# Third MLP product: float32r hi/lo splitting of one 128-row contraction chunk, with Scalar and Pool producing the parts and the Pool tick reordered

A Trainium2 kernel in raw Bass, reviewed for correctness before it was run.

## The reference

~~~python
import numpy as np
import jax
import jax.numpy as jnp
def _softmax(x, axis=-1):
    return jax.nn.softmax(x, axis=axis)
def _gelu(x):
    return jax.nn.gelu(x, approximate=True)
def _silu(x):
    return jax.nn.silu(x)
def _sigmoid(x):
    return jax.nn.sigmoid(x)
def _layernorm(x, axis=-1, eps=1e-05):
    m = jnp.mean(x, axis=axis, keepdims=True)
    v = jnp.var(x, axis=axis, keepdims=True)
    return (x - m) / jnp.sqrt(v + eps)
def _scatter_add(tgt, idx, src, axis=0):
    return tgt.at[idx].add(src)
def _segment_sum(src, seg, n):
    return jax.ops.segment_sum(src, seg, n)
kernel_name = 'mk_gnn_preln_d2_gnn_r64_d87d3c'
def setup_inputs(seed: int=0):
    np.random.seed(seed)
    _w = jnp.asarray
    def _rec_inputs():
        import jax
        import jax.numpy as jnp
        _gk = jax.random.key(seed)
        x = -0.0003713 + 1 * jax.random.normal(jax.random.fold_in(_gk, 1), (100000, 128), jnp.float32)
        src = jax.random.randint(jax.random.fold_in(_gk, 2), (25000,), 0, 100000, jnp.int32)
        dst = jnp.minimum((100000 * jax.random.uniform(jax.random.fold_in(_gk, 3), (25000,)) ** 2.0).astype(jnp.int32), 99999)
        _o = jnp.argsort(dst, stable=True)
        src = src[_o]
        dst = dst[_o]
        edge_attr_64 = 0.000189758 + 1.00013 * jax.random.normal(jax.random.fold_in(_gk, 13), (25000, 64), jnp.float32)
        return (x, src, dst, edge_attr_64)
    x, src, dst, edge_attr_64 = _rec_inputs()
    def _L0_gnn_setup():
        import jax, jax.numpy as jnp
        import numpy as np
        N_NODES = 100000
        N_EDGES = 12500
        F_IN = 128
        def _seg_mean(vals, idx, deg, n):
            s = jax.ops.segment_sum(vals, idx, num_segments=n)
            return s / jnp.maximum(deg, 1.0)[:, None]
        key = jax.random.key(seed)
        ks = jax.random.split(key, 8)
        feat = jax.random.normal(ks[0], (N_NODES, F_IN), dtype=jnp.float32)
        src = jax.random.randint(ks[1], (N_EDGES,), 0, N_NODES, dtype=jnp.int32)
        dst = jax.random.randint(ks[2], (N_EDGES,), 0, N_NODES, dtype=jnp.int32)
        scale1 = 1.0 / np.sqrt(3 * F_IN)
        W1 = jax.random.normal(ks[3], (3 * F_IN, F_IN), dtype=jnp.float32) * scale1
        b1 = jax.random.normal(ks[4], (F_IN,), dtype=jnp.float32) * scale1
        W2 = jax.random.normal(ks[5], (3 * F_IN, F_IN), dtype=jnp.float32) * scale1
        b2 = jax.random.normal(ks[6], (F_IN,), dtype=jnp.float32) * scale1
        return {'feat': feat, 'src': src, 'dst': dst, 'W1': W1, 'b1': b1, 'W2': W2, 'b2': b2}
    _L0_gnn_all = _L0_gnn_setup()
    _L0_gnn_in = {k: v for k, v in _L0_gnn_all.items() if k in ('W1', 'b1', 'W2', 'b2')}
    del _L0_gnn_all
    def _L1_gnn_setup():
        import jax, jax.numpy as jnp
        import numpy as np
        N_NODES = 50000
        N_EDGES = 12500
        N_GRAPHS = 64
        NEG_SLOPE = 0.01
        def leaky_relu(x):
            return jnp.where(x >= 0, x, NEG_SLOPE * x)
        key = jax.random.key(seed)
        ks = jax.random.split(key, 10)
        x = jax.random.normal(ks[0], (N_NODES, 128), dtype=jnp.float32)
        edge_index = jax.random.randint(ks[1], (2, N_EDGES), 0, N_NODES, dtype=jnp.int64)
        edge_attr = jax.random.normal(ks[2], (N_EDGES, 64), dtype=jnp.float32)
        u = jax.random.normal(ks[3], (N_GRAPHS, 64), dtype=jnp.float32)
        batch = jnp.sort(jax.random.randint(ks[4], (N_NODES,), 0, N_GRAPHS, dtype=jnp.int64))
        s1 = 1.0 / np.sqrt(256)
        w1 = jax.random.uniform(ks[5], (256, 256), jnp.float32, -s1, s1)
        b1 = jnp.zeros((256,), jnp.float32)
        w2 = jax.random.uniform(ks[6], (256, 256), jnp.float32, -s1, s1)
        b2 = jnp.zeros((256,), jnp.float32)
        w3 = jax.random.uniform(ks[7], (256, 128), jnp.float32, -s1, s1)
        b3 = jnp.zeros((128,), jnp.float32)
        return {'x': x, 'edge_index': edge_index, 'edge_attr': edge_attr, 'u': u, 'batch': batch, 'w1': w1, 'b1': b1, 'w2': w2, 'b2': b2, 'w3': w3, 'b3': b3}
    _L1_gnn_all = _L1_gnn_setup()
    _L1_gnn_in = {k: v for k, v in _L1_gnn_all.items() if k in ('u', 'w1', 'b1', 'w2', 'b2', 'w3', 'b3')}
    del _L1_gnn_all
    return {'x': x, 'src': src, 'dst': dst, 'edge_attr_64': edge_attr_64, 'L0_gnn_W1': _L0_gnn_in['W1'], 'L0_gnn_b1': _L0_gnn_in['b1'], 'L0_gnn_W2': _L0_gnn_in['W2'], 'L0_gnn_b2': _L0_gnn_in['b2'], 'L1_gnn_u': _L1_gnn_in['u'], 'L1_gnn_w1': _L1_gnn_in['w1'], 'L1_gnn_b1': _L1_gnn_in['b1'], 'L1_gnn_w2': _L1_gnn_in['w2'], 'L1_gnn_b2': _L1_gnn_in['b2'], 'L1_gnn_w3': _L1_gnn_in['w3'], 'L1_gnn_b3': _L1_gnn_in['b3']}
def reference(x, src, dst, edge_attr_64, L0_gnn_W1, L0_gnn_b1, L0_gnn_W2, L0_gnn_b2, L1_gnn_u, L1_gnn_w1, L1_gnn_b1, L1_gnn_w2, L1_gnn_b2, L1_gnn_w3, L1_gnn_b3):
    import jax
    import jax.numpy as jnp
    def _L0_gnn_ref(feat, src, dst, W1, b1, W2, b2):
        import jax, jax.numpy as jnp
        import numpy as np
        N_NODES = 100000
        N_EDGES = 12500
        F_IN = 128
        def _seg_mean(vals, idx, deg, n):
            s = jax.ops.segment_sum(vals, idx, num_segments=n)
            return s / jnp.maximum(deg, 1.0)[:, None]
        n = feat.shape[0]
        ones = jnp.ones((src.shape[0],), dtype=feat.dtype)
        deg_in = jax.ops.segment_sum(ones, dst, num_segments=n)
        deg_out = jax.ops.segment_sum(ones, src, num_segments=n)
        def layer(h, W, b, act):
            fwd_neigh = _seg_mean(h[src], dst, deg_in, n)
            bwd_neigh = _seg_mean(h[dst], src, deg_out, n)
            out = jnp.concatenate([h, fwd_neigh, bwd_neigh], axis=1) @ W + b
            return act(out)
        h = layer(feat, W1, b1, jax.nn.relu)
        h = layer(h, W2, b2, lambda x: x)
        return h
    def _L1_gnn_ref(x, edge_index, edge_attr, u, batch, w1, b1, w2, b2, w3, b3):
        import jax, jax.numpy as jnp
        import numpy as np
        N_NODES = 50000
        N_EDGES = 12500
        N_GRAPHS = 64
        NEG_SLOPE = 0.01
        def leaky_relu(x):
            return jnp.where(x >= 0, x, NEG_SLOPE * x)
        col = edge_index[1]
        agg = jax.ops.segment_sum(edge_attr, col, num_segments=x.shape[0])
        h = jnp.concatenate([x, agg, u[batch]], axis=1)
        h = leaky_relu(h @ w1 + b1)
        h = leaky_relu(h @ w2 + b2)
        return h @ w3 + b3
    edge_index = jnp.stack([src, dst])
    batch0 = jnp.zeros((100000,), jnp.int32)
    h = jnp.maximum(_layernorm(x, axis=-1), 0.0)
    x = x + _L0_gnn_ref(h, src, dst, L0_gnn_W1, L0_gnn_b1, L0_gnn_W2, L0_gnn_b2)
    h = jnp.maximum(_layernorm(x, axis=-1), 0.0)
    x = x + _L1_gnn_ref(h, edge_index, edge_attr_64, L1_gnn_u, batch0, L1_gnn_w1, L1_gnn_b1, L1_gnn_w2, L1_gnn_b2, L1_gnn_w3, L1_gnn_b3)
    return x
_drawn_inputs = setup_inputs
def setup_inputs(seed=0):
    import zlib
    import numpy as np
    out = dict(_drawn_inputs(seed))
    spreads = {'L1_gnn_b1': (0.0, 0.564), 'L1_gnn_b2': (0.0, 0.1), 'L1_gnn_b3': (0.0, 0.1)}
    factors = {'edge_attr_64': 2.998}
    for name, (base, spread) in spreads.items():
        noise = np.random.default_rng([zlib.crc32(name.encode()), seed]).standard_normal(out[name].shape)
        drawn = base * np.exp(spread * noise) if base else spread * noise
        out[name] = jnp.asarray(drawn.astype(out[name].dtype))
    for name, factor in factors.items():
        out[name] = (out[name] * factor).astype(out[name].dtype)
    return out
~~~

## The kernel before

This version passed the check below.

Parts that the change does not touch are left out, as marked.

~~~python
from contextlib import ExitStack
import concourse.bass as bass
from concourse import mybir
ALU = mybir.AluOpType
ACT = mybir.ActivationFunctionType
F32 = mybir.dt.float32
F32R = mybir.dt.float32r
BF16 = mybir.dt.bfloat16
F16 = mybir.dt.float16
I32 = mybir.dt.int32
P = 128
EPS = 1e-5
SLOPE = 0.01
def gnn_kernel(nc, x, src, dst, edge_attr, W1, b1, W2, b2, u, w1, b1m, w2, b2m, w3, b3, out):
    N, F = x.shape
    E, FA = edge_attr.shape
    H = w1.shape[1]
    HB = H // P
    ROW = F + FA
    T = 4
    BLK = T * P
    EG = 2 * P
    G = (E + EG - 1) // EG
    GS = 2 * EG
    STEPS = 2 * G
    assert F == P and 2 * FA == P and (STEPS - 1) * BLK < N <= STEPS * BLK and STEPS % 4 == 0
    TAIL = E - (G - 1) * EG
    HI = STEPS * T
    NK = HI * P
    assert N + EG <= NK
    DUMP = NK
    NR = NK + GS
    HALF = HI // 2
    assert (NR - N) % 8 == 0 and (NR - N) // 8 <= P and NR % (4 * P) == 0
    CH = 7
    CW = HI // CH
    assert CW * CH == HI and CW <= P and HALF <= 512
    pre1 = nc.dram_tensor("pre1", (NR, F), F32, kind="Internal").ap()
    node1 = nc.dram_tensor("node1", (NR, ROW), F32, kind="Internal").ap()
    msg1 = nc.dram_tensor("msg1", (G, P, 4, F), F32, kind="Internal").ap()
    msg2 = nc.dram_tensor("msg2", (G, P, 2, F), F32, kind="Internal").ap()
    keyrow = nc.dram_tensor("keyrow", (G, GS), F32, kind="Internal").ap()
    recip_in = nc.dram_tensor("recip_in", (NK, 1), F32, kind="Internal").ap()
    recip_out = nc.dram_tensor("recip_out", (NK, 1), F32, kind="Internal").ap()
    with ExitStack() as ctx:
        def sb(name, shape, dt=F32):
            return ctx.enter_context(nc.sbuf_tensor(name, shape, dt))
        def during(stage):
            return lambda name, shape, dt=F32: stage.enter_context(nc.sbuf_tensor(name, shape, dt))
        def sem(name):
            return ctx.enter_context(nc.semaphore(name))
        bank = [ctx.enter_context(nc.psum_tensor(f"bank{i}", [P, 512], F32)) for i in range(8)]
        ident = sb("ident", [P, P])
        later = sb("later", [P, GS])
        dumpcol = sb("dumpcol", [P, 4])
        W1s = sb("W1s", [P, 3, F])
        W2s = sb("W2s", [P, 3, F])
        b1col = sb("b1col", [P, 1])
        b2s = sb("b2s", [P, F])
        w1x = sb("w1x", [P, H])
        w1a = sb("w1a", [P, H])
        w1u = sb("w1u", [FA, H])
        u0 = sb("u0", [FA, 1])
        w2s = sb("w2s", [P, HB, H])
        w1x_hi, w1x_lo = sb("w1x_hi", [P, H], F32R), sb("w1x_lo", [P, H], F32R)
        w1a_hi, w1a_lo = sb("w1a_hi", [P, H], F32R), sb("w1a_lo", [P, H], F32R)
        w2_hi, w2_lo = sb("w2_hi", [P, HB, H], F32R), sb("w2_lo", [P, HB, H], F32R)
        w3s = sb("w3s", [P, HB, F])
        b3s = sb("b3s", [P, F])
        bias1 = sb("bias1", [P, HB])
        bias2 = sb("bias2", [P, HB])
        bias1_small = sb("bias1_small", [P, HB])
        bias2_small = sb("bias2_small", [P, HB])
        keys = sb("keys", [P, 2, 4, G])
        repkey = sb("repkey", [P, 4, G])
        recip = sb("recip", [P, 4, G])
        recip_buf = sb("recip_buf", [P, 4, 2])
        eps = sb("eps", [P, 1])
        rows = sb("rows", [P, 4, 6, F])
        resid = sb("resid", [P, 4, T, F])
        normed = sb("normed", [P, 4, 6, F])
        stats = sb("stats", [P, 4, 6, 6])
        moments = sb("moments", [P, 4, 6, 2])
        spread = sb("spread", [P, 4, 6])
        rstd = sb("rstd", [P, 4, 6])
        index = sb("index", [P, 4, 4], I32)
        hT = sb("hT", [P, 4, 6, P])
# ... lines 88 to 107 left out
            own = during(stage)
            group_msg = own("group_msg", [P, 2, 4, ROW])
            keyall = own("keyall", [P, 2, GS])
            same = own("same", [P, 2, 4, GS])
            masked = own("masked", [P, 4, GS])
            repeats = own("repeats", [P, 2, 4])
            todump = own("todump", [P, 2, 4])
            rep_index = own("rep_index", [P, 2, 4], I32)
            summed = own("summed", [P, 2, 4, ROW])
        with ExitStack() as stage:
            own = during(stage)
            h_hi, h_lo = own("h_hi", [P, BLK], F32R), own("h_lo", [P, BLK], F32R)
            a_parts = own("a_parts", [P, BLK], F32R)
            small1 = own("small1", [P, HB, BLK])
            z1 = own("z1", [P, 2, HB, BLK])
            z1_hi, z1_lo = own("z1_hi", [P, 2, HB, BLK], F32R), own("z1_lo", [P, 2, HB, BLK], F32R)
            small2 = own("small2", [P, HB, BLK])
            z2 = own("z2", [P, HB, BLK])
        block = ctx.enter_context(nc.Block())
        s_w = sem("weights_loaded")
        s_bias = sem("mlp_biases_loaded")
        s_pool_const = sem("pool_constants")
        s_pads = sem("ids_pads_written")
        s_ids = sem("ids_loaded")
        s_zeroed = sem("rows_and_columns_zeroed")
        s_idsf = sem("ids_as_floats")
        s_keyrow = sem("keyrow_stored")
        s_keysT = sem("keys_transposed")
        s_keys = sem("keys_ready")
        s_vprep = sem("vector_prelude_steps")
        s_onehot = sem("onehots_written")
        s_count = sem("onehots_counted")
        s_deg = sem("degrees_ready")
        s_degT = sem("degrees_transposed")
        s_degc = sem("degrees_copied")
        s_recip = sem("recip_tables_stored")
        s_ub = sem("u_product_ready")
# ... lines 145 to 183 left out
                    self.moved = sem(f"{n}_offset_chosen")
                self.index = sem(f"{n}_index_ready")
                self.mm = sem(f"{n}_summed_product")
                self.copied = sem(f"{n}_sums_copied")
                self.done = [sem(f"{n}_added{b}") for b in range(2)]
        passed = {nc.scalar.engine: sem("scalar_waits_passed"), nc.vector.engine: sem("vector_waits_passed"), nc.gpsimd.engine: sem("pool_waits_passed")}
        A, C = Dense("a"), Dense("c")
        B, D = Scatter("b"), Scatter("d")
        e_load = [sem(f"e_rows_loaded{b}") for b in range(4)]
        e_x = [sem(f"e_x_added{b}") for b in range(4)]
        e_store = [sem(f"e_out_stored{b}") for b in range(4)]
        e_stats, e_moments, e_spread = sem("e_stats"), sem("e_moments"), sem("e_spread")
        e_rstd, e_normed, e_resid = sem("e_rstd"), sem("e_normed"), sem("e_resid_biased")
        e_T, e_hi, e_ahi, e_lo = sem("e_transposed"), sem("e_h_hi"), sem("e_a_hi"), sem("e_h_and_a_lo")
        e_L1, e_small1, e_z1 = sem("e_L1"), sem("e_small1"), sem("e_z1")
        e_z1hi, e_z1lo = sem("e_z1_hi"), sem("e_z1_lo")
        s_whi, s_split = sem("weights_rounded"), sem("weights_split")
        e_L2, e_small2, e_z2 = sem("e_L2"), sem("e_small2"), sem("e_z2")
        e_L3, e_out = sem("e_L3"), sem("e_out")
        def sweep(eng, n, step):
            step(0)
            with eng.Fori(1, n - 2) as j:
                step(j)
            for j in range(n - 2, n):
                step(j)
        class Step:
            def __init__(self, q, r):
                q, self.b = q + r // 4, r % 4
                self.k, self.turn, self.g, self.half = q * 4 + self.b, q + 1, q * 2 + self.b // 2, self.b % 2
                self.known = isinstance(q, int)
                self.exists = not self.known or 0 <= self.k < STEPS
                self.last = self.known and self.k == STEPS - 1
            def after(self, n):
                return not self.known or self.k >= n
        def ticks(eng, tick, lag):
            for t in range(8):
                tick(lambda n, t=t: Step(0, t - n))
            with eng.Fori(2, STEPS // 4 - 1) as q:
                for t in range(4):
                    tick(lambda n, t=t: Step(q, t - n))
            for t in range(4 + lag):
                tick(lambda n, t=t: Step(STEPS // 4 - 1, t - n))
        def hold(eng):
            eng.sem_inc(passed[eng.engine], 1)
        def before(g, n):
            return not isinstance(g, int) or g >= n
        def block_of(table, st):
            base = N - BLK if st.last else st.k * BLK
            return table[bass.ds(base, BLK), :].rearrange("(p t) f -> p t f", t=T)
        @block.sync
        def _(sp):
            for dst_ap, src_ap in ((W1s[:], W1.rearrange("(c p) f -> p c f", p=P)),
                                   (W2s[:], W2.rearrange("(c p) f -> p c f", p=P)),
                                   (b2s[:], b2.rearrange("(a f) -> a f", a=1).to_broadcast([P, F])),
                                   (w1x[:], w1[0:F, :]), (w1a[0:FA, :], w1[F:ROW, :]), (w1a[FA:P, :], w1[F:ROW, :]),
                                   (w1u[:], w1[ROW:ROW + FA, :]),
                                   (u0[:], u[0:1, :].rearrange("a f -> f a")),
                                   (w2s[:], w2.rearrange("(c p) f -> p c f", p=P)),
                                   (w3s[:], w3.rearrange("(c p) f -> p c f", p=P)),
                                   (b3s[:], b3.rearrange("(a f) -> a f", a=1).to_broadcast([P, F]))):
                sp.dma_start(dst_ap, src_ap).then_inc(s_w, 16)
# ... lines 245 to 250 left out
            for col, vec in ((bias1, b1m), (bias2, b2m), (b1col, b1)):
                sp.dma_start(col[:], vec.rearrange("(m p) -> p m", p=P), allow_slow_non_contiguous=True).then_inc(s_bias, 16)
            sp.wait_ge(s_idsf, 1)
            sp.dma_start(keyrow, ids[:]).then_inc(s_keyrow, 16)
# ... lines 255 to 266 left out
            def dense(S, source, target):
                def load(st):
                    if st.after(4):
                        sp.wait_ge(S.normed if S is A else S.T, st.k - 3)
                    sp.dma_start(rows[:, st.b, 0:T, :], block_of(source, st)).then_inc(S.load[st.b], 16)
                def tick(at):
                    st = at(3)
                    if st.exists:
# ... lines 275 to 328 left out
            for k in range(2):
                load(Step(0, k))
            def tick(at):
                st = at(-2)
                if st.exists:
# ... lines 334 to 344 left out
        def _(pool):
# ... lines 346 to 349 left out
            pool.iota(iota_hi[:], pattern=[[1, HALF]], base=0, channel_multiplier=0,
                      allow_small_or_imprecise_dtypes=True).then_inc(s_pool_const, 1)
            pool.iota(iota_lo[:], pattern=[[1, 2 * P]], base=0, channel_multiplier=0,
                      allow_small_or_imprecise_dtypes=True).then_inc(s_pool_const, 1)
            pool.iota(dumpi[:], pattern=[[P, 4]], base=DUMP, channel_multiplier=1).then_inc(s_pool_const, 1)
            pool.wait_ge(s_pool_const, 6)
# ... lines 356 to 360 left out
            def gather(S, st, table):
                b = st.b
                if st.after(4):
                    pool.wait_ge(S.centred if S is A else S.T, st.k - 3)
                pool.wait_ge(S.index, st.k + 1)
# ... lines 366 to 370 left out
            def gather_recip(st):
                if st.after(4):
                    pool.wait_ge(s_kept, st.k - 3)
                    hold(pool)
# ... lines 375 to 408 left out
            for k in range(2):
                gather_recip(Step(0, k))
            def tick(at):
                st = at(-2)
                if st.exists:
                    gather_recip(st)
                st = at(-3)
                if st.exists:
                    gather(A, st, x)
            ticks(pool, tick, 0)
            pool.wait_ge(s_kept, STEPS)
            scatter(B, A, pre1, F)
            for b in range(2):
                pool.wait_ge(B.done[b], 64 * G // 2)
            ticks(pool, lambda at: gather(C, at(0), pre1), 0)
            pool.wait_ge(C.T, STEPS)
            scatter(D, C, node1, ROW)
            def add_x(st):
                pool.wait_ge(e_load[st.b], 32 * st.turn)
                pool.dma_start(node_out[:, st.b, :, 0:F], block_of(x, st), accum_op=ALU.add).then_inc(e_x[st.b], 16)
            add_x(Step(0, 0))
            def tick(at):
                st = at(-1)
                if st.exists:
                    add_x(st)
                st = at(0)
                if st.exists:
                    b = st.b
                    pool.wait_ge(e_x[b], 16 * st.turn)
                    if st.after(4):
                        pool.wait_ge(e_out, st.k - 3)
                    for s in range(T):
                        last = pool.tensor_tensor(resid[:, b, s, :], node_out[:, b, s, 0:F], b3s[:], ALU.add)
                    last.then_inc(e_resid, 1)
                st = at(2)
                if st.exists:
                    for m in range(HB):
                        pool.wait_ge(e_z1hi, st.k * HB + (m + 1))
                        if st.after(2):
                            pool.wait_ge(e_L2, st.k * HB + (HB - 2 * HB))
                        pool.tensor_tensor(z1_lo[:, st.b % 2, m, :], z1[:, st.b % 2, m, :], z1_hi[:, st.b % 2, m, :].bitcast(F32),
                                           ALU.subtract).then_inc(e_z1lo, 1)
            ticks(pool, tick, 2)
        @block.scalar
        def _(act):
            act.wait_ge(s_keys, 1)
            def stage_index(S, st):
                if st.after(4):
                    act.wait_ge(S.gather[st.b], (32 if S is A else 16) * (st.turn - 1))
                    if S is A:
                        act.wait_ge(S.recip[st.b], 16 * (st.turn - 1))
                act.activation(index[:, st.b, :].rearrange("p (a s) -> p a s", a=2),
                               keys[:, :, st.half::2, bass.ds(st.g, 1)].rearrange("p a s g -> p a (s g)"),
                               ACT.Copy).then_inc(S.index, 1)
            def copy_hT(S, st):
                bias = b1col[:, 0:1] if S is C else 0.0
                act.wait_ge(S.T, st.k + 1)
                o = 2 * (st.b % 2)
                act.activation(hT[:, st.b, 0:4, :].rearrange("p s f -> p (s f)"), bank[o][:], ACT.Relu, bias=bias)
                e = 2 if S is A else 1
                act.activation(hT[:, st.b, T:T + e, :].rearrange("p s f -> p (s f)"), bank[o + 1][:, 0:e * P], ACT.Relu,
                               bias=bias).then_inc(S.hT, 1)
            def copy_edge(S, st):
                if st.after(4):
                    act.wait_ge(S.store_edge[st.b], 16 * (st.turn - 1))
                    hold(act)
                products = bank[5 + 2 * (st.b % 2)]
                last = act.activation(edge_out[:, st.b, 0, :], products[:, 0:P], ACT.Copy,
                                      scale=endscale[:, st.b:st.b + 1] if S is A else recip[:, st.half, bass.ds(st.g, 1)])
                if S is A:
                    last = act.activation(edge_out[:, st.b, 1, :], products[:, P:2 * P], ACT.Copy,
                                          scale=rstd[:, st.b, T + 1:T + 2])
                last.then_inc(S.edge, 1)
            act.wait_ge(s_eps, 1)
            for k in range(3):
                stage_index(A, Step(0, k))
            def tick(at):
                st = at(1)
                if st.exists:
                    act.wait_ge(A.negmean, st.k + 1)
                    if st.after(4):
                        act.wait_ge(A.T, st.k - 3)
                    for s in range(2):
# ... lines 492 to 494 left out
                    act.wait_ge(A.recip[st.b], 16 * st.turn)
                    act.activation(recip[:, st.half, bass.ds(st.g, 1)], recip_buf[:, st.b, 0:1], ACT.Copy)
                    act.wait_ge(A.rstd, st.k + 1)
                    act.activation(endscale[:, st.b:st.b + 1], recip_buf[:, st.b, 0:1], ACT.Copy,
                                   scale=rstd[:, st.b, T:T + 1]).then_inc(s_kept, 1)
                st = at(3)
                if st.exists:
                    act.wait_ge(A.mm, st.k + 1)
                    if st.after(4):
                        act.wait_ge(A.store_node[st.b], 16 * (st.turn - 1))
                    act.activation(node_out[:, st.b, :, 0:F], bank[4 + 2 * (st.b % 2)][:].rearrange("p (t f) -> p t f", t=T),
                                   ACT.Copy).then_inc(A.node, 1)
                    act.wait_ge(s_kept, st.k + 1)
                    copy_edge(A, st)
# ... lines 509 to 516 left out
                if st.exists:
                    copy_hT(A, st)
            ticks(act, tick, 3)
            def end_index(S, g, b):
                act.activation(index[:, b, 0:2], (keys[:, 1, 2:4, bass.ds(g, 1)] if S is B else
                                                  keys[:, 0, 0:2, bass.ds(g, 1)]).rearrange("p s g -> p (s g)"),
                               ACT.Copy).then_inc(S.end_index, 1)
            def end_rows(S, g, b, uses):
                act.wait_ge(S.end[b], 32 * uses)
# ... lines 526 to 532 left out
            def end_messages(S, g, b, uses):
                if S is B:
                    act.activation(recip[:, 2:4, bass.ds(g, 1)].rearrange("p s g -> p (s g)"), recip_buf[:, b, :],
                                   ACT.Copy).then_inc(s_src_kept, 1)
                    act.wait_ge(S.msg[b], 16 * uses)
                    for s in range(2):
                        last = act.activation(group_msg[:, b, 2 + s, 0:F], group_msg[:, b, 2 + s, 0:F], ACT.Copy,
                                              scale=recip_buf[:, b, s:s + 1])
                else:
# ... lines 542 to 545 left out
                    for s in range(2):
                        last = act.activation(group_msg[:, b, 2 + s, 0:F], bank[2 + b][:, s * P:(s + 1) * P], ACT.Copy,
                                              scale=recip[:, 2 + s, bass.ds(g, 1)])
                last.then_inc(S.end_msg, 1)
            def scatter(S):
# ... lines 551 to 554 left out
                def step(g, b, uses):
                    if S is B:
# ... lines 557 to 559 left out
                        for c in range(2):
                            last = act.activation(summed[:, b, 2 * c:2 * c + 2, 0:F],
                                                  bank[4 + 2 * b + c][:].rearrange("p (s f) -> p s f", s=2)[:, :, 0:F],
                                                  ACT.Copy)
                        last.then_inc(S.copied, 1)
                    if not isinstance(g, int) or g + 1 < G:
# ... lines 566 to 569 left out
            for k in range(3):
                stage_index(C, Step(0, k))
            def tick(at):
                st = at(-3)
                if st.exists:
# ... lines 575 to 578 left out
                st = at(2)
                if st.exists:
                    act.wait_ge(C.mm, st.k + 1)
                    copy_edge(C, st)
            act.wait_ge(s_kept, STEPS)
            act.wait_ge(s_src_kept, G)
            ticks(act, tick, 2)
            scatter(D)
            act.wait_ge(s_b1c, 4)
            def scaled(st, products, first_bank, bias_small, small, ready):
                for m in range(HB):
                    act.wait_ge(products, st.k * HB + (m + 1))
                    act.activation(small[:, m, :], bank[first_bank + m][:], ACT.Identity, scale=SLOPE,
                                   bias=bias_small[:, m:m + 1]).then_inc(ready, 1)
            def tick(at):
                st = at(4)
                if st.exists:
                    scaled(st, e_L2, 2, bias2_small, small2, e_small2)
                st = at(2)
                if st.exists:
                    scaled(st, e_L1, 0, bias1_small, small1, e_small1)
                st = at(1)
                if st.exists:
                    act.wait_ge(e_T, st.k + 1)
                    act.activation(h_hi[:], bank[5][:], ACT.Relu).then_inc(e_hi, 1)
                    act.activation(a_parts[:], bank[6][:], ACT.Copy).then_inc(e_ahi, 1)
                st = at(2)
                if st.exists:
                    for m in range(HB):
                        act.wait_ge(e_z1, st.k * HB + (m + 1))
                        if st.after(2):
                            act.wait_ge(e_L2, st.k * HB + (HB - 2 * HB))
                        act.activation(z1_hi[:, st.b % 2, m, :], z1[:, st.b % 2, m, :], ACT.Copy).then_inc(e_z1hi, 1)
                st = at(0)
                if st.exists:
                    act.wait_ge(e_moments, st.k + 1)
                    act.activation(spread[:, st.b, 0:T], moments[:, st.b, 0:T, 1], ACT.Sqrt, bias=eps[:, 0:1])\
                        .then_inc(e_spread, 1)
            ticks(act, tick, 4)
        @block.vector
        def _(dve):
# ... lines 620 to 639 left out
                    dve.tensor_scalar(onehot_lo[:, s, :], iota_lo[:], hilo[:, 1, s, bass.ds(g, 1)], None, ALU.is_equal)
                    dve.tensor_scalar(onehot_hi[:, s, :], iota_hi[:], hilo[:, 0, s, bass.ds(g, 1)], None, ALU.is_equal)\
                        .then_inc(s_onehot, 1)
            sweep(dve, G // 2, lambda j: [onehots(j * 2 + b) for b in range(2)])
            dve.wait_ge(s_count, 4 * G)
            for c in range(2):
                blocks = degree[:, c].rearrange("p (h l) -> p l h", l=2)
                for h in range(2):
                    last = dve.tensor_scalar(blocks[:, h, :], bank[2 * c + h][:, 0:HALF], 1.0, None, ALU.max)
                last.then_inc(s_vprep, 1)
                dve.wait_ge(s_vprep, 6 + c)
                dve.reciprocal(degree[:, c], degree[:, c]).then_inc(s_deg, 1)
            for c in range(2):
                dve.wait_ge(s_degT, c + 1)
                dve.tensor_copy(degree_T[:, c, 0:4, :], bank[4 + 2 * c][0:CW, :].rearrange("p (c f) -> p c f", f=P))
                dve.tensor_copy(degree_T[:, c, 4:CH, :], bank[5 + 2 * c][0:CW, 0:(CH - 4) * P].rearrange("p (c f) -> p c f", f=P))\
                    .then_inc(s_degc, 1)
            dve.wait_ge(s_w, 16 * 11)
            pairs = ((w1x, w1x_hi, w1x_lo), (w1a, w1a_hi, w1a_lo), (w2s, w2_hi, w2_lo))
            for w, hi, _ in pairs:
                dve.tensor_copy(hi[:], w[:]).then_inc(s_whi, 1)
            dve.wait_ge(s_whi, len(pairs))
            for w, hi, lo in pairs:
                dve.tensor_tensor(lo[:], w[:], hi[:].bitcast(F32), ALU.subtract).then_inc(s_split, 1)
            dve.wait_ge(s_ub, 1)
            dve.wait_ge(s_bias, 48)
            dve.tensor_tensor(bias1[:], bank[0][:, 0:HB], bias1[:], ALU.add).then_inc(s_b1c, 1)
            dve.wait_ge(s_b1c, 1)
            dve.tensor_scalar(bias1_small[:], bias1[:], SLOPE, None, ALU.mult).then_inc(s_b1c, 1)
            dve.tensor_scalar(bias2_small[:], bias2[:], SLOPE, None, ALU.mult).then_inc(s_b1c, 2)
            def stats_of(st, s_stats, n, source):
                for s in range(n):
                    last = dve.bn_stats(stats[:, st.b, s, :], source(st.b, s))
                last.then_inc(s_stats, 1)
            def moments_of(st, s_stats, s_moments, n):
                dve.wait_ge(s_stats, st.k + 1)
                hold(dve)
                for s in range(n):
                    last = dve.bn_aggr(moments[:, st.b, s, :], stats[:, st.b, s, :])
                last.then_inc(s_moments, 1)
            def rstd_of(st, s_spread, s_rstd, n):
                dve.wait_ge(s_spread, st.k + 1)
                dve.reciprocal(rstd[:, st.b, 0:n], spread[:, st.b, 0:n]).then_inc(s_rstd, 1)
            def normalise(st, s_rstd, s_normed, s_read, n, source):
                if st.after(4):
                    dve.wait_ge(s_read, st.k - 3)
                dve.wait_ge(s_rstd, st.k + 1)
                for s in range(n):
                    last = dve.tensor_scalar(normed[:, st.b, s, :], source(st.b, s), moments[:, st.b, s, 0:1],
                                             rstd[:, st.b, s:s + 1], ALU.subtract, ALU.mult)
                last.then_inc(s_normed, 1)
            def tick(at):
                st, previous = at(0), at(1)
                if st.exists:
# ... lines 694 to 696 left out
                if previous.exists:
                    rstd_of(previous, A.spread, A.rstd, 6)
                    dve.wait_ge(A.moments, previous.k + 1)
                    if previous.after(4):
                        dve.wait_ge(A.centred, previous.k - 3)
                    dve.tensor_scalar(negmean[:, previous.b, :], moments[:, previous.b, T:T + 2, 0], -1.0, None, ALU.mult)\
# ... lines 703 to 705 left out
                if previous.exists:
                    normalise(previous, A.rstd, A.normed, A.T, T, lambda b, s: rows[:, b, s, :])
            ticks(dve, tick, 1)
            def same_keys(S, g, b, uses):
                dve.wait_ge(S.keyall[b], 16 * uses)
# ... lines 711 to 716 left out
            def scatter_B(S):
                def step(g, b, uses):
# ... lines 719 to 723 left out
                    dve.tensor_tensor(todump[:, b, :], dumpcol[:], keys[:, 1, :, bass.ds(g, 1)].rearrange("p s g -> p (s g)"),
                                      ALU.subtract).then_inc(S.todump, 1)
                    dve.wait_ge(S.todump, g + 1)
                    dve.scalar_tensor_tensor(out=todump[:, b, :], in0=repeats[:, b, :], scalar=0.0, in1=todump[:, b, :],
# ... lines 728 to 737 left out
            scatter_B(B)
            def tick(at):
                st = at(2)
                if st.exists:
                    dve.wait_ge(C.mm, st.k + 1)
                    if st.after(4):
                        dve.wait_ge(C.store_node[st.b], 16 * (st.turn - 1))
                    dve.tensor_tensor(node_out[:, st.b, :, 0:F], bank[4 + 2 * (st.b % 2)][:].rearrange("p (t f) -> p t f", t=T),
                                      b2s[:].unsqueeze(1).to_broadcast([P, T, F]), ALU.add).then_inc(C.node, 1)
            ticks(dve, tick, 2)
            same_keys(D, 0, 0, 1)
            def step(g, b, uses):
# ... lines 750 to 761 left out
            def leaky(st, small_ready, first_bank, bias, small, z, ready):
                for m in range(HB):
                    dve.wait_ge(small_ready, st.k * HB + (m + 1))
                    dve.scalar_tensor_tensor(out=z[:, m, :], in0=bank[first_bank + m][:], scalar=bias[:, m:m + 1],
                                             in1=small[:, m, :], op0=ALU.add, op1=ALU.max).then_inc(ready, 1)
            def tick(at):
                st = at(1)
                if st.exists:
# ... lines 770 to 775 left out
                if st.exists:
                    if st.after(2):
                        dve.wait_ge(e_z1lo, st.k * HB - HB)
                    leaky(st, e_small1, 0, bias1, small1, z1[:, st.b % 2], e_z1)
                st = at(1)
# ... lines 781 to 802 left out
        def _(pe):
# ... lines 804 to 849 left out
            def scatter(S, with_attr):
# ... lines 851 to 857 left out
                def end_products(g, b):
# ... lines 859 to 861 left out
                    for s in range(2):
                        last = pe.matmul(bank[2 + b][:, s * P:(s + 1) * P], hT[:, b, s, :], W2s[:, 2, :],
                                         start=True, stop=True)
                    last.then_inc(S.end_mm, 1)
                if with_attr:
# ... lines 867 to 890 left out
            pe.wait_ge(s_b1c, 1)
            def tick(at):
                if at(2).exists:
                    dense_products(A, at(2), W1s)
                if at(1).exists:
                    dense_transposes(A, at(1), normed, a_ready)
            ticks(pe, tick, 2)
            pe.wait_ge(A.edge, STEPS)
            scatter(B, False)
            def c_ready(st):
                pe.wait_ge(C.load[st.b], 16 * st.turn)
                pe.wait_ge(C.gather[st.b], 16 * st.turn)
            pe.wait_ge(B.copied, G)
            def tick(at):
                if at(1).exists:
                    dense_transposes(C, at(1), rows, c_ready)
                if at(2).exists:
                    dense_products(C, at(2), W2s)
            ticks(pe, tick, 2)
            pe.wait_ge(C.edge, STEPS)
            pe.wait_ge(C.node, STEPS)
            scatter(D, True)
            pe.wait_ge(D.copied, G)
            def tick(at):
                st = at(2)
                if st.exists:
                    pe.wait_ge(e_lo, st.k + 1)
                    for m in range(HB):
                        c = slice(m * P, (m + 1) * P)
                        if st.after(1):
                            pe.wait_ge(e_z1, st.k * HB + (m + 1 - HB))
                        pe.matmul(bank[m][:], w1x_hi[:, c], h_hi[:], start=True, stop=False)
                        pe.matmul(bank[m][:], w1x_hi[:, c], h_lo[:], start=False, stop=False)
                        pe.matmul(bank[m][:], w1x_lo[:, c], h_hi[:], start=False, stop=False)
                        pe.matmul(bank[m][:], w1a_hi[:, c], a_parts[:], start=False, stop=False)
                        pe.matmul(bank[m][:], w1a_lo[0:FA, c], a_parts[0:FA, :], start=False, stop=True).then_inc(e_L1, 1)
                st = at(1)
                if st.exists:
                    pe.wait_ge(e_normed, st.k + 1)
                    if st.after(1):
                        pe.wait_ge(e_lo, st.k)
                    for s in range(T):
                        pe.transpose(bank[5][:, s * P:(s + 1) * P], normed[:, st.b, s, :], ident[:])
                        last = pe.transpose(bank[6][:, s * P:(s + 1) * P],
                                            node_out[:, st.b, s, F:F + P], ident[:])
                    last.then_inc(e_T, 1)
                st = at(4)
                if st.exists:
                    pe.wait_ge(e_z2, st.k * HB + HB)
                    if st.after(1):
                        pe.wait_ge(e_out, st.k)
                    for s in range(T):
                        for c in range(HB):
                            last = pe.matmul(bank[4][:, s * P:(s + 1) * P], z2[:, c, s * P:(s + 1) * P], w3s[:, c, :],
                                             start=(c == 0), stop=(c == HB - 1))
                    last.then_inc(e_L3, 1)
                st = at(3)
                if st.exists:
                    pe.wait_ge(e_z1lo, st.k * HB + HB)
                    d = st.b % 2
                    for m in range(HB):
                        cols = slice(m * P, (m + 1) * P)
                        if st.after(1):
                            pe.wait_ge(e_z2, st.k * HB + (m + 1 - HB))
                        for c in range(HB):
                            pe.matmul(bank[2 + m][:], w2_hi[:, c, cols], z1_hi[:, d, c, :], start=(c == 0), stop=False)
                            pe.matmul(bank[2 + m][:], w2_hi[:, c, cols], z1_lo[:, d, c, :], start=False, stop=False)
                            last = pe.matmul(bank[2 + m][:], w2_lo[:, c, cols], z1_hi[:, d, c, :], start=False,
                                             stop=(c == HB - 1))
                        last.then_inc(e_L2, 1)
            pe.wait_ge(s_split, 3)
            ticks(pe, tick, 4)
_INS = ['x', 'src', 'dst', 'edge_attr_64', 'L0_gnn_W1', 'L0_gnn_b1', 'L0_gnn_W2', 'L0_gnn_b2', 'L1_gnn_u',
        'L1_gnn_w1', 'L1_gnn_b1', 'L1_gnn_w2', 'L1_gnn_b2', 'L1_gnn_w3', 'L1_gnn_b3']
def kernel(**inputs):
    import numpy as _np
    import concourse.bacc as _bacc
    from concourse import mybir as _mybir
    from concourse.bass_utils import run_bass_kernel_spmd as _run
    nc = _bacc.Bacc("TRN2", target_bir_lowering=False, num_devices=1)
    arrays, args = {}, []
    for name in _INS:
        a = _np.ascontiguousarray(inputs[name])
        arrays[f"in_{name}_dram"] = a
        args.append(nc.dram_tensor(f"in_{name}_dram", a.shape, _mybir.dt.from_np(a.dtype), kind="ExternalInput").ap())
    shape = arrays["in_x_dram"].shape
    args.append(nc.dram_tensor("out_0_dram", shape, _mybir.dt.from_np(_np.dtype('float32')), kind="ExternalOutput").ap())
    gnn_kernel(nc, *args)
    r = _run(nc, [arrays], core_ids=[0])
    return r.results[0]["out_0_dram"]
~~~

## The change

The last MLP product ran wholly as float32 matmuls. The change gives contraction chunk 0 the split that the first two products already use: ACT rounds `z2[:, 0, :]` into `z2_hi`, Pool subtracts to get `z2_lo`, and `w3_hi`/`w3_lo` are made once in the prelude. PE runs the float32 product of chunk 1 first and then adds three float32r products in the same PSUM group. The Pool tick is reordered so that the new remainder and the `z1` remainder come before the residual addition, and its drain is lengthened to four ticks.

~~~diff
--- before.py
+++ after.py
@@ -65,8 +65,9 @@
         w1x_hi, w1x_lo = sb("w1x_hi", [P, H], F32R), sb("w1x_lo", [P, H], F32R)
         w1a_hi, w1a_lo = sb("w1a_hi", [P, H], F32R), sb("w1a_lo", [P, H], F32R)
         w2_hi, w2_lo = sb("w2_hi", [P, HB, H], F32R), sb("w2_lo", [P, HB, H], F32R)
         w3s = sb("w3s", [P, HB, F])
+        w3_hi, w3_lo = sb("w3_hi", [P, F], F32R), sb("w3_lo", [P, F], F32R)
         b3s = sb("b3s", [P, F])
         bias1 = sb("bias1", [P, HB])
         bias2 = sb("bias2", [P, HB])
         bias1_small = sb("bias1_small", [P, HB])
@@ -122,8 +123,9 @@
             z1 = own("z1", [P, 2, HB, BLK])
             z1_hi, z1_lo = own("z1_hi", [P, 2, HB, BLK], F32R), own("z1_lo", [P, 2, HB, BLK], F32R)
             small2 = own("small2", [P, HB, BLK])
             z2 = own("z2", [P, HB, BLK])
+            z2_hi, z2_lo = own("z2_hi", [P, BLK], F32R), own("z2_lo", [P, BLK], F32R)
         block = ctx.enter_context(nc.Block())
         s_w = sem("weights_loaded")
         s_bias = sem("mlp_biases_loaded")
         s_pool_const = sem("pool_constants")
@@ -198,8 +200,9 @@
         e_L1, e_small1, e_z1 = sem("e_L1"), sem("e_small1"), sem("e_z1")
         e_z1hi, e_z1lo = sem("e_z1_hi"), sem("e_z1_lo")
         s_whi, s_split = sem("weights_rounded"), sem("weights_split")
         e_L2, e_small2, e_z2 = sem("e_L2"), sem("e_small2"), sem("e_z2")
+        e_z2hi, e_z2lo = sem("e_z2_hi"), sem("e_z2_lo")
         e_L3, e_out = sem("e_L3"), sem("e_out")
         def sweep(eng, n, step):
             step(0)
             with eng.Fori(1, n - 2) as j:
@@ -430,8 +433,20 @@
             def tick(at):
                 st = at(-1)
                 if st.exists:
                     add_x(st)
+                st = at(4)
+                if st.exists:
+                    pool.wait_ge(e_z2hi, st.k + 1)
+                    pool.tensor_tensor(z2_lo[:], z2[:, 0, :], z2_hi[:].bitcast(F32), ALU.subtract).then_inc(e_z2lo, 1)
+                st = at(2)
+                if st.exists:
+                    for m in range(HB):
+                        pool.wait_ge(e_z1hi, st.k * HB + (m + 1))
+                        if st.after(2):
+                            pool.wait_ge(e_L2, st.k * HB + (HB - 2 * HB))
+                        pool.tensor_tensor(z1_lo[:, st.b % 2, m, :], z1[:, st.b % 2, m, :], z1_hi[:, st.b % 2, m, :].bitcast(F32),
+                                           ALU.subtract).then_inc(e_z1lo, 1)
                 st = at(0)
                 if st.exists:
                     b = st.b
                     pool.wait_ge(e_x[b], 16 * st.turn)
@@ -439,17 +454,9 @@
                         pool.wait_ge(e_out, st.k - 3)
                     for s in range(T):
                         last = pool.tensor_tensor(resid[:, b, s, :], node_out[:, b, s, 0:F], b3s[:], ALU.add)
                     last.then_inc(e_resid, 1)
-                st = at(2)
-                if st.exists:
-                    for m in range(HB):
-                        pool.wait_ge(e_z1hi, st.k * HB + (m + 1))
-                        if st.after(2):
-                            pool.wait_ge(e_L2, st.k * HB + (HB - 2 * HB))
-                        pool.tensor_tensor(z1_lo[:, st.b % 2, m, :], z1[:, st.b % 2, m, :], z1_hi[:, st.b % 2, m, :].bitcast(F32),
-                                           ALU.subtract).then_inc(e_z1lo, 1)
-            ticks(pool, tick, 2)
+            ticks(pool, tick, 4)
         @block.scalar
         def _(act):
             act.wait_ge(s_keys, 1)
             def stage_index(S, st):
@@ -593,8 +600,10 @@
             def tick(at):
                 st = at(4)
                 if st.exists:
                     scaled(st, e_L2, 2, bias2_small, small2, e_small2)
+                    act.wait_ge(e_z2, st.k * HB + 1)
+                    act.activation(z2_hi[:], z2[:, 0, :], ACT.Copy).then_inc(e_z2hi, 1)
                 st = at(2)
                 if st.exists:
                     scaled(st, e_L1, 0, bias1_small, small1, e_small1)
                 st = at(1)
@@ -654,14 +663,14 @@
                 dve.tensor_copy(degree_T[:, c, 0:4, :], bank[4 + 2 * c][0:CW, :].rearrange("p (c f) -> p c f", f=P))
                 dve.tensor_copy(degree_T[:, c, 4:CH, :], bank[5 + 2 * c][0:CW, 0:(CH - 4) * P].rearrange("p (c f) -> p c f", f=P))\
                     .then_inc(s_degc, 1)
             dve.wait_ge(s_w, 16 * 11)
-            pairs = ((w1x, w1x_hi, w1x_lo), (w1a, w1a_hi, w1a_lo), (w2s, w2_hi, w2_lo))
+            pairs = ((w1x[:], w1x_hi, w1x_lo), (w1a[:], w1a_hi, w1a_lo), (w2s[:], w2_hi, w2_lo), (w3s[:, 0, :], w3_hi, w3_lo))
             for w, hi, _ in pairs:
-                dve.tensor_copy(hi[:], w[:]).then_inc(s_whi, 1)
+                dve.tensor_copy(hi[:], w).then_inc(s_whi, 1)
             dve.wait_ge(s_whi, len(pairs))
             for w, hi, lo in pairs:
-                dve.tensor_tensor(lo[:], w[:], hi[:].bitcast(F32), ALU.subtract).then_inc(s_split, 1)
+                dve.tensor_tensor(lo[:], w, hi[:].bitcast(F32), ALU.subtract).then_inc(s_split, 1)
             dve.wait_ge(s_ub, 1)
             dve.wait_ge(s_bias, 48)
             dve.tensor_tensor(bias1[:], bank[0][:, 0:HB], bias1[:], ALU.add).then_inc(s_b1c, 1)
             dve.wait_ge(s_b1c, 1)
@@ -939,11 +948,16 @@
                     pe.wait_ge(e_z2, st.k * HB + HB)
                     if st.after(1):
                         pe.wait_ge(e_out, st.k)
                     for s in range(T):
-                        for c in range(HB):
-                            last = pe.matmul(bank[4][:, s * P:(s + 1) * P], z2[:, c, s * P:(s + 1) * P], w3s[:, c, :],
-                                             start=(c == 0), stop=(c == HB - 1))
+                        cols = slice(s * P, (s + 1) * P)
+                        for c in range(1, HB):
+                            pe.matmul(bank[4][:, cols], z2[:, c, cols], w3s[:, c, :], start=(c == 1), stop=False)
+                        if s == 0:
+                            pe.wait_ge(e_z2lo, st.k + 1)
+                        pe.matmul(bank[4][:, cols], z2_hi[:, cols], w3_hi[:], start=False, stop=False)
+                        pe.matmul(bank[4][:, cols], z2_lo[:, cols], w3_hi[:], start=False, stop=False)
+                        last = pe.matmul(bank[4][:, cols], z2_hi[:, cols], w3_lo[:], start=False, stop=True)
                     last.then_inc(e_L3, 1)
                 st = at(3)
                 if st.exists:
                     pe.wait_ge(e_z1lo, st.k * HB + HB)
@@ -957,9 +971,9 @@
                             pe.matmul(bank[2 + m][:], w2_hi[:, c, cols], z1_lo[:, d, c, :], start=False, stop=False)
                             last = pe.matmul(bank[2 + m][:], w2_lo[:, c, cols], z1_hi[:, d, c, :], start=False,
                                              stop=(c == HB - 1))
                         last.then_inc(e_L2, 1)
-            pe.wait_ge(s_split, 3)
+            pe.wait_ge(s_split, 4)
             ticks(pe, tick, 4)
 _INS = ['x', 'src', 'dst', 'edge_attr_64', 'L0_gnn_W1', 'L0_gnn_b1', 'L0_gnn_W2', 'L0_gnn_b2', 'L1_gnn_u',
         'L1_gnn_w1', 'L1_gnn_b1', 'L1_gnn_w2', 'L1_gnn_b2', 'L1_gnn_w3', 'L1_gnn_b3']
 def kernel(**inputs):
~~~

## The check

The check is the build for the chip, then a run in the instruction-level simulator with its race detector on. The run must end, and the outputs must be finite and agree with the reference within bounds. The ways it can end:

A. it passes
B. a data race: two accesses to the same memory (SBUF, PSUM or DRAM) that nothing orders, a PSUM bank conflict among them
C. a semaphore race: a wait that different increments can meet, or an increment or clear that is not ordered with a wait and can change what the wait sees
D. deadlock or hang: instructions wait on each other for ever, whether the build finds the cycle, the simulator stops, or the run times out
E. NaN or inf turns up in an output or on the way
F. wrong values: finite, but they differ from the reference by more than the check allows
G. a read of memory that was never written or still holds another tile's data, or an access out of bounds
H. the build refuses the kernel: no space, an operand or instruction that the hardware rules do not allow, or a check of the builder such as low-precision accumulation
I. the chip stops the program with an error

## The review, before the run

**Cyclic waits (largest risk).** Let t be the tick.
- ACT now runs `small2(t-4)`, waits `e_z2 >= (t-4)*HB + 1`, writes `z2_hi(t-4)`, and only then makes `small1(t-2)`.
- DVE must therefore produce `z2(t-4)` chunk 0 before anything that needs ACT's later work in the tick. The visible `leaky(st, e_small1, ...)` for t-2 is such work.
- If the second `leaky` stood after it, ACT and DVE would block each other at t=4.
- The DVE lines that decide this (770–775 and 781–802) are left out. ACT already served step t-4 before t-2, and `small2`'s input was finished at the end of PE's previous tick, so `z2` first is the natural DVE order. This place deserves the least trust.

**Pool order.**
- `resid(t)` waits `e_out >= t-3`, that is `out(t-4)`. This needs L3(t-4), which now needs `z2_lo(t-4)`. Pool places `z2_lo` before `resid`, so that cycle is avoided.
- `z1_lo(t-2)` needs `z1_hi(t-2)`, which needs L1, the transposes of t-1 and `z1`. None of these needs `resid(t)`.
- `add_x(t+1)` depends on a load whose buffer belonged to step t-3, so it does not depend on the new work.

**Counts.**
- `e_z2hi` and `e_z2lo` each rise by one per step, and both are awaited at `st.k + 1`.
- `e_z2` rises HB=2 per step; ACT waits `2k+1` (chunk 0), PE waits `2k+2`. Each of these semaphores has one incrementing engine.
- `s_whi` and `s_split` reach 4; the waits are `len(pairs)` and 4.
- `ticks(pool, tick, 4)` runs t=0..7 in the epilogue, so `at(4)` ends at STEPS-1=195. With the old lag of 2 the last two `z2_lo` steps would have been missing.

**Single-buffered `z2_hi`, `z2_lo`.**
- PE reads of step k end before `last.then_inc(e_L3, 1)`. PE issues L2(k+1) after L3(k), and ACT waits on that L2 before `small2(k+1)`. DVE's `z2(k+1)` follows, then `e_z2`, then the new `z2_hi`. The WAR on `z2_hi` is closed.
- Pool overwrites `z2_lo` only after `e_z2hi` of k+1, so it is covered too.
- Pool's own reads of `z2_hi` and `z2[:, 0, :]` end before `e_z2lo`. PE awaits that before the split products, so the next writes of both come later.
- PE sees `z2_hi` through `e_z2lo`, because Pool had waited `e_z2hi`. The `z1` path uses the same pattern.

**PSUM bank 4.**
- The guard `pe.wait_ge(e_out, st.k)` still precedes the first write.
- For each s, `start=(c == 1)` opens the group, three accumulating products follow, and `stop=True` is on the last.
- The Trainium skill's page "PSUM — Partial Sum Buffer" says a starting matmul clears the written bits of the whole bank but not its data. Each 128-column group finishes before the next starts, so no open partial sum is lost.

**Prelude and space.**
- `w3s` is among the 11 loads behind `dve.wait_ge(s_w, 16 * 11)`. `w3s[:, 0, :]` is [128,128] and matches `w3_hi`.
- The persistent addition is 1 KiB per partition and the stage addition 4 KiB. The E stage grows from about 42 to 46 KiB, and the visible total stays well below the roughly 208 KiB usable.
- Stage memory shared with the scatter is written only after D's products, copies and loads have been ordered through PE and DVE.

**Dtypes and numerics.**
- Every float32r operand comes from an instruction with a float32r output, as for `z1`. Both matmul operands are float32r.
- N is 128 instead of 512, and the group mixes float32 with float32r. No rule in view forbids either.
- `hi*hi + lo*hi + hi*lo` drops only `lo*lo`. Chunk 1 is still full float32, and each chunk is counted once.

Chances: A 71%, B 5%, C 2%, D 13%, E 0.5%, F 3%, G 1%, H 4%, I 0.5%.

Forecast: A

## The result

The version passed the check.

## An earlier try

An earlier version of this change deadlocked:

~~~text
DeadlockException: Deadlock detected!
simulate(): machine quiescent with 52 timeline(s) still parked — deadlock:
  core 0 I-1710: parked on SemWait { wait: SyncWait { sync_type: semaphore, id: 249, ant_name: Some("e_out"), wait_mode: sem_ge_imm, wait_value: Some(1), wait_reg: None }, receive_overhead_ns: 35 }
  core 0 I-1711: parked on DeviceAcquire { device: Engine { engine: Pool, component: WAIT_STAGE }, role: OTHER, parts: DeviceParts { mask: 65535, mode: 0 } }
  core 0 I-1712: parked on DeviceAcquire { device: Engine { engine: Pool, component: WAIT_STAGE }, role: OTHER, parts: DeviceParts { mask: 65535, mode: 0 } }
  core 0 I-1713: parked on DeviceAcquire { device: Engine { engine: Pool, component: WAIT_STAGE }, role: OTHER, parts: DeviceParts { mask: 65535, mode: 0 } }
  core 0 I-1715: parked on DeviceAcquire { device: Engine { engine: Pool, component: WAIT_STAGE }, role: OTHER, parts: DeviceParts { mask: 65535, mode: 0 } }
  core 0 I-1717: parked on DeviceAcquire { device: Engine { engine: Pool, component: WAIT_STAGE }, role: OTHER, parts: DeviceParts { mask: 65535, mode: 0 } }
[cut]
~~~

From that version to this one:

~~~diff
--- before.py
+++ after.py
@@ -428,39 +428,39 @@
             scatter(D, C, node1, ROW)
             def add_x(st):
                 pool.wait_ge(e_load[st.b], 32 * st.turn)
                 pool.dma_start(node_out[:, st.b, :, 0:F], block_of(x, st), accum_op=ALU.add).then_inc(e_x[st.b], 16)
             add_x(Step(0, 0))
             def tick(at):
                 st = at(-1)
                 if st.exists:
                     add_x(st)
+                st = at(4)
+                if st.exists:
+                    pool.wait_ge(e_z2hi, st.k + 1)
+                    pool.tensor_tensor(z2_lo[:], z2[:, 0, :], z2_hi[:].bitcast(F32), ALU.subtract).then_inc(e_z2lo, 1)
+                st = at(2)
+                if st.exists:
+                    for m in range(HB):
+                        pool.wait_ge(e_z1hi, st.k * HB + (m + 1))
+                        if st.after(2):
+                            pool.wait_ge(e_L2, st.k * HB + (HB - 2 * HB))
+                        pool.tensor_tensor(z1_lo[:, st.b % 2, m, :], z1[:, st.b % 2, m, :], z1_hi[:, st.b % 2, m, :].bitcast(F32),
+                                           ALU.subtract).then_inc(e_z1lo, 1)
                 st = at(0)
                 if st.exists:
                     b = st.b
                     pool.wait_ge(e_x[b], 16 * st.turn)
                     if st.after(4):
                         pool.wait_ge(e_out, st.k - 3)
                     for s in range(T):
                         last = pool.tensor_tensor(resid[:, b, s, :], node_out[:, b, s, 0:F], b3s[:], ALU.add)
                     last.then_inc(e_resid, 1)
-                st = at(4)
-                if st.exists:
-                    pool.wait_ge(e_z2hi, st.k + 1)
-                    pool.tensor_tensor(z2_lo[:], z2[:, 0, :], z2_hi[:].bitcast(F32), ALU.subtract).then_inc(e_z2lo, 1)
-                st = at(2)
-                if st.exists:
-                    for m in range(HB):
-                        pool.wait_ge(e_z1hi, st.k * HB + (m + 1))
-                        if st.after(2):
-                            pool.wait_ge(e_L2, st.k * HB + (HB - 2 * HB))
-                        pool.tensor_tensor(z1_lo[:, st.b % 2, m, :], z1[:, st.b % 2, m, :], z1_hi[:, st.b % 2, m, :].bitcast(F32),
-                                           ALU.subtract).then_inc(e_z1lo, 1)
             ticks(pool, tick, 4)
         @block.scalar
         def _(act):
             act.wait_ge(s_keys, 1)
             def stage_index(S, st):
                 if st.after(4):
                     act.wait_ge(S.gather[st.b], (32 if S is A else 16) * (st.turn - 1))
                     if S is A:
                         act.wait_ge(S.recip[st.b], 16 * (st.turn - 1))
~~~

## Which parts matter

Each of these was run through the same check:

- the change without its part at lines 434 to 434 (from `st = at(0)`) of the kernel before: deadlocked ("DeadlockException: Deadlock detected! / simulate(): machine quiescent with 42 timeline(s) still parked — deadlock: /   core 0 I-1702: parked on SemWait { wait: SyncWait { sync_type: semaphore, id: 249, ant_name: Some("e_out"), wait_mode: sem_ge_imm, wait_value: Some(1), wait_reg: None }, receive_overhead_ns: 35 }")
- the change without its part at lines 443 to 597 (from `st = at(2)`) of the kernel before: failed with a data race ("RaceCondition: Single-core race (core 0) / WRITE(z1_lo) without proper synchronization with prior op WRITE(z1_lo) which is Pool instruction #1988, but this WRITE is only synchronized with Pool instructions through #15. / Prior Instruction I-1687 :  PL TensorTensor wait:S[e_z1_hi]>=1 out=[dt.float32r@z1_lo_set:[[2048, 128], [1, 512]]] in=[dt.float32@z1_set:[[2048, 128], [1, 512]], dt.float32@z1_hi_set:[[2048, 128], [1, 512]]] op=AluOpType.subtract  update:S[e_z1_lo]++1")
- the change without its part at lines 943 to 961 (from `for c in range(HB):`) of the kernel before: failed with a data race ("RaceCondition: Single-core race (core 0) / WRITE(z2) without proper synchronization with prior op READ(z2) which is Pool instruction #2002, but this WRITE is only synchronized with Pool instructions through #1996. / Prior Instruction I-1709 :  PL TensorTensor wait:S[e_z2_hi]>=1 out=[dt.float32r@z2_lo_set:[[512, 128], [1, 512]]] in=[dt.float32@z2_set:[[1024, 128], [1, 512]], dt.float32@z2_hi_set:[[512, 128], [1, 512]]] op=AluOpType.subtract  update:S[e_z2_lo]++1")

## Why

**Pool's order against `e_out` (decided by the earlier try).** In both versions Pool's residual block waits `pool.wait_ge(e_out, st.k - 3)`. For step 4 that value is 1, the output of step 0. That output needs L3 of step 0. PE now holds the split products of L3 behind `pe.wait_ge(e_z2lo, st.k + 1)`, and only Pool raises `e_z2lo`.
- In the earlier try, Pool's tick 4 held the residual block first (the waiter). The `at(4)` block that raises `e_z2lo` (the holder) came after it.
- Pool thus waited for an output that needed an instruction behind it in its own stream. The message fits: one wait on `e_out` with `wait_value: Some(1)`, then entries parked on Pool's `WAIT_STAGE`.
- The passing version puts the `at(4)` block before the residual block. The diff between the two tries is that move plus the `z1_lo` block.
- The old kernel could keep the residual early, because its L3 needed nothing from Pool in the same tick.

**ACT against DVE.** ACT waits `act.wait_ge(e_z2, st.k * HB + 1)` before it makes `small1` of step t-2. The DVE `leaky` for `z1` of that step waits for this `small1`. Had DVE made `z2` of step t-4 after that `leaky`, neither could move. Since the run ended, DVE makes it earlier. The lines that would show this are left out above.

**Reuse of `z2` (decided by a run).** Pool's subtraction is a new reader of `z2[:, 0, :]`. With the PE part undone, the detector reported `WRITE(z2)` against Pool's `READ(z2)`. So PE's wait on `e_z2lo` does two jobs: it makes `z2_lo` and, through Pool's wait on `e_z2hi`, `z2_hi` ready, and it carries Pool's read into PE's later increments. PE issues L2 of step k+1 after L3 of step k. ACT's `small2` waits for that L2, and DVE's next `z2` waits for `small2`.

**Reuse of `z2_hi` and `z2_lo`.** Both are single buffers. The next `z2_hi` follows `e_L2` and `e_z2` of step k+1, so it comes after L3 of step k. The next `z2_lo` follows that `z2_hi` through `e_z2hi`.

**Counts.** G = 98 and STEPS = 196. `ticks(pool, tick, 4)` gives eight epilogue ticks, so `at(4)` reaches step 195. A lag of 2 would end at step 193 and leave PE waiting for step 194 (not run alone). `s_split` rises to 4 and PE waits for 4; with 3, the `w3_lo` write would lack a direct wait (not run alone).

**Bank 4.** Each 128-column group starts with the float32 product of chunk 1 (`start=(c == 1)`) and closes with `stop=True` before the next group starts. The outputs agreed within bounds, so the mixed group and the dropped `lo*lo` term were acceptable to the check.

**What the evidence leaves open.** The run without the inserted blocks had no producer for either remainder, so its deadlock says nothing finer about order. The run without lines 443 to 597 kept the old `z1_lo` block beside the new one. It failed on the double write of `z1_lo`, which says nothing about the lag or `z2_hi`. Whether `z1_lo` also had to move ahead of the residual is not run. The code suggests it did not: L3 of step t-4 does not need `z1_lo` of step t-2.

## On a chip

The pass does not show how a chip rounds float32r, or how it accumulates float32 and float32r products in one PSUM group; the pages give the accumulation rule in general but speak neither of float32r rounding nor of such a mixed group. It also does not show whether the split makes the kernel faster, since no timing is given.

## The review in hindsight

The forecast was right. The deciding step is the one on Pool's order: "This needs L3(t-4), which now needs `z2_lo(t-4)`. Pool places `z2_lo` before `resid`, so that cycle is avoided." It describes the very cycle that stopped the earlier try, found by following `e_out` back through L3 to Pool itself.

A second step was confirmed by a run as far as `z2` goes (the report does not name `z2_hi`): "PE awaits that before the split products, so the next writes of both come later." With the PE part undone, the next `z2` write raced with Pool's read.

The review gave least trust to the DVE order of `z2` against `z1`. It reasoned correctly that the wrong order would block ACT and DVE, and it used the old ACT order to judge the hidden lines. The pass bears that out.

The wording "If the second `leaky` stood after it" is loose, since it leaves the reader to infer that the `z2` call is meant.

## What to carry to other kernels

When an engine gains a new producing step, follow every wait that stands earlier in that engine's tick back to its source. If the chain now passes through an instance of the new step that comes later in the same engine's stream, that instance cannot stay behind the wait, as the deadlock of the earlier try shows. A new reader of a reused buffer also needs a path to the next writer; here the consumer's wait on the reader's semaphore supplied it, and undoing that part gave a race.
